# A change to a kernel

A Trainium2 kernel in raw Bass. Each change is traced through the code before it is run; then its result is given, and at the end why.

## The inputs

The reference program's inputs, by name, type and shape:

~~~text
x: float32 [1, 4096, 512]
ctx_1024: float32 [1, 3202, 512]
L0_attn_qk_w: float32 [512, 1024]
L0_attn_qk_b: float32 [1024]
L0_attn_lepe_w: float32 [3, 512, 512]
L0_attn_lepe_b: float32 [512]
L0_xattn_Wk: float32 [512, 512]
L0_xattn_Wv: float32 [512, 512]
L0_xattn_bv: float32 [512]
L0_xattn_Wq: float32 [512, 512]
L0_xattn_bq: float32 [512]
L0_xattn_Wo: float32 [512, 512]
L0_xattn_bo: float32 [512]
L0_ffn_w1: float32 [2048, 512]
L0_ffn_b1: float32 [2048]
L0_ffn_w2: float32 [512, 2048]
L0_ffn_b2: float32 [512]
~~~

## The kernel

This version passes the check below. Parts that the changes do not touch are left out, as marked.

~~~python
from contextlib import ExitStack
import concourse.bass as bass
from concourse import mybir
F32 = mybir.dt.float32
F16 = mybir.dt.float16
ALU = mybir.AluOpType
ACT = mybir.ActivationFunctionType
AX_X = mybir.AxisListType.X
P = 128
N, C, M, H = 4096, 512, 3202, 2048
T = 512
NB = N // T
SUB = T // P
CT = C // P
HT = H // P
KT = M // P
KX = M - KT * P
# ... lines 18 to 24 left out
WS = 32.0
SCALE = float(C) ** -0.5
HEAD = 32
# ... lines 28 to 30 left out
def build(nc, d):
    with ExitStack() as ctx:
# ... lines 33 to 35 left out
        def sem(name, owner):
            s = ctx.enter_context(nc.semaphore(name))
            heads.append((owner, s))
            return s
        def start(owner, eng):
            for who, s in heads:
                if who == owner:
                    eng.sem_inc(s, HEAD)
        bank = [ctx.enter_context(nc.psum_tensor(f"bank{i}", [P, 512], F32)) for i in range(8)]
        ident = sb("ident", P)
        ones = sb("ones", P)
        tail_k = sb("tail_k", CT * 2 * KX, F16)
        tail_v = sb("tail_v", C, F16)
        tail_bias = sb("tail_bias", KX)
# ... lines 50 to 66 left out
        arena = sb("arena", ARENA)
        class Carve:
# ... lines 69 to 78 left out
            def f16(self, *shape):
                n = 1
                for k in shape:
                    n *= k
                v = arena[:, self.at:self.at + (n + 1) // 2].bitcast(F16)[:, 0:n]
                self.at += (n + 1) // 2
                assert self.at <= ARENA, self.at
                return self.shaped(v, shape)
# ... lines 87 to 106 left out
        def row_of(name):
            return d[name].rearrange("(a n) -> a n", a=1).to_broadcast([P, C])
        def mm3(pe, out, w, x, first, last):
            pe.matmul(out, w[0], x[0], start=first, stop=False)
            pe.matmul(out, w[0], x[1], start=False, stop=False)
            return pe.matmul(out, w[1], x[0], start=False, stop=last)
        class Norm:
# ... lines 114 to 124 left out
            def vector_moments(self, dve, n, par, i):
# ... lines 126 to 136 left out
                nc.vector.tensor_tensor(ve[:, :], mv_v[:, :, 1], ve[:, :], ALU.add).then_inc(self.step, 1)
            def vector_rstd(self, dve, n):
# ... lines 139 to 146 left out
                nc.vector.tensor_scalar(r1[:, :], r1[:, :], -0.5, 1.5, ALU.mult, ALU.add).then_inc(self.step, 1)
# ... lines 148 to 157 left out
            def tensor_turn(self, pe, n, par):
                for s in range(SUB):
                    pe.wait_ge(self.xn_ready, HEAD + n * 4 + s + 1)
                    for j in range(CT):
                        last = pe.transpose(bank[4 + j][:, s * P:(s + 1) * P],
                                            self.xn[par][:, s, j * P:(j + 1) * P], ident[:, :])
                last.then_inc(self.turned, 1)
            def scalar_hi(self, act, n, par):
                act.wait_ge(self.turned, HEAD + n + 1)
                for j in range(CT):
                    nc.scalar.activation(self.xT[par][0][:, j, :], bank[4 + j][:, :], ACT.Copy).then_inc(self.hi, 1)
# ... lines 169 to 175 left out
        a_w = (a.f16(CT, C), a.f16(CT, C))
        a_x = [a.f32(SUB, C) for _ in range(2)]
        a_xn = [a.f32(SUB, C) for _ in range(2)]
        a_xT = [(a.f16(CT, T), a.f16(CT, T)) for _ in range(2)]
# ... lines 180 to 189 left out
        zeros16 = a.f16(512)
# ... lines 191 to 199 left out
        a_store = [sem(f"a_store{u}", "sp") for u in range(2)]
# ... lines 201 to 210 left out
        b_w = (top.f16(CT, C), top.f16(CT, C))
        b_lw = (top.f16(4 * CT, C), top.f16(4 * CT, C))
        raw_at = top.at
        b_lraw = top.f32(3 * CT, C)
        b_xT = (top.f16(CT, HALO), top.f16(CT, HALO))
        b_mix = Carve(top.at).f32(2, C)
        b_V = [None] * 4
        for k in (2, 3):
            b_V[k] = (top.f16(CT, PAIRS), top.f16(CT, PAIRS))
        under = Carve(raw_at + 2 * CT * C)
        for k in (0, 1):
            b_V[k] = (under.f16(CT, PAIRS), under.f16(CT, PAIRS))
# ... lines 223 to 226 left out
        f_sum = [b.f32(4 * C) for _ in range(2)]
# ... lines 228 to 245 left out
        b_lrow = b.f32(C)
# ... lines 247 to 250 left out
        f_signs = b.f16(4 * C)
        assert b.at <= A_END
        b_qwlo = sem("b_qwlo", "dve")
        b_qwhi = sem("b_qwhi", "act")
        b_qload = sem("b_qload", None)
        b_lowload = sem("b_lowload", None)
# ... lines 257 to 269 left out
        b_kvset = sem("b_kvset", "dve")
# ... lines 271 to 283 left out
        b_store = [sem(f"b_store{u}", "sp") for u in range(2)]
        kvc = Carve()
        kp = (kvc.f16(CT, KT * P), kvc.f16(CT, KT * P))
        vp = (kvc.f16(KT, C), kvc.f16(KT, C))
        s = Carve(kvc.at)
        s_A = (s.f16(CT, C), s.f16(CT, C))
        s_B = (s.f16(CT, C), s.f16(CT, C))
        s_ctxp = [(s.f16(CT, T), s.f16(CT, T)) for _ in range(2)]
        s_ctx0 = s.f32(CT, T)
        s_bvw = s.f32(4, P)
# ... lines 294 to 300 stand in the diff
        s_wload = sem("s_wload", None)
        s_vload = sem("s_vload", None)
        s_prod = sem("s_prod", "pe")
        s_hi = sem("s_hi", "act")
        s_lo = sem("s_lo", "dve")
        s_uwd = sem("s_uwd", "dve")
        s_tps = sem("s_tps", "pe")
        s_thi = sem("s_thi", "act")
        s_tlo = sem("s_tlo", "dve")
        s_tst = sem("s_tst", "sp")
        s_tbias = sem("s_tbias", "dve")
# ... lines 312 to 317 left out
        s_khi = sem("s_khi", "act")
        s_klo = sem("s_klo", "dve")
        s_vps = sem("s_vps", "pe")
        s_vhi = sem("s_vhi", "act")
        s_vlo = sem("s_vlo", "dve")
        s_bps = sem("s_bps", "pe")
        s_kbs = sem("s_kbs", "dve")
# ... lines 325 to 330 stand in the diff
        f_alpha = sem("f_alpha", "dve")
        c = Carve(kvc.at)
        c_S = c.f32(KT, T)
        c_xT = [(c.f16(CT, T), c.f16(CT, T))] * 2
# ... lines 335 to 340 stand in the diff
        c_mb = c_mx
        c_sum = c.f32(T)
        c_mcol = c.f32(SUB)
        c_mtile = c.f32(SUB)
        c_rinv = c.f32(SUB)
        c_den = c.f32(SUB)
        c_ts = c.f32(SUB, KX)
        c_tmax = c.f32(SUB)
        c_td = c.f32(SUB, KX)
        c_tp = c.f32(SUB, KX)
        c_tsum = c.f32(SUB)
        c_th = c.f16(SUB, KX)
        c_t3 = c.f32(SUB, 3 * KX)
        c_tT = c.f16(T)
# ... lines 355 to 362 left out
        c_max = sem("c_max", "dve")
        c_mt = sem("c_mt", "pe")
        c_mstep = sem("c_mstep", "dve")
        c_mps = sem("c_mps", "pe")
        c_mbd = sem("c_mbd", "dve")
        c_sub = sem("c_sub", "dve")
        c_exp = sem("c_exp", "act")
# ... lines 370 to 375 stand in the diff
        c_xb = sem("c_xb", "pool")
        c_x2 = sem("c_x2", "dve")
        c_store = [sem(f"c_store{u}", "sp") for u in range(2)]
        Cn = Norm("c", c_x, c_xn, c_xT, c_load)
        e = Carve()
        d_w1 = e.f16(CT, H)
        d_w2 = e.f16(HT, C)
# ... lines 383 to 386 left out
        d_xT = [(e.f16(CT, T), e.f16(CT, T))] * 2
        d_gh = e.f16(HT, T)
        d_gl = e.f16(HT, T)
# ... lines 390 to 405 left out
        d_store = [sem(f"d_store{u}", "sp") for u in range(2)]
        Dn = Norm("d", d_x, d_xn, d_xT, d_load)
        def after_a(eng):
            eng.wait_ge(a_kvdone, HEAD + 4 * NB)
            eng.wait_ge(a_krdone, HEAD + 4 * NB)
            for u in range(2):
                eng.wait_ge(a_store[u], HEAD + 16 * NB)
        def after_b(eng):
            eng.wait_ge(b_mev, HEAD + 8 * NB)
            eng.wait_ge(b_aps, HEAD + 4 * NB)
            eng.wait_ge(f_store, HEAD + 16 * NB)
            for u in range(2):
                eng.wait_ge(b_store[u], HEAD + 16 * NB // 2)
        CH = M // T
        def after_s(eng):
            eng.wait_ge(s_klo, HEAD + 4 * (CH + 1))
# ... lines 422 to 428 stand in the diff
            eng.wait_ge(c_add, HEAD + (KT - 1) * NB)
        block = ctx.enter_context(nc.Block())
        @block.sync
        def _(sp):
            start("sp", sp)
            def pair_loop(body):
                with sp.Fori(0, NB // 2 - 1) as i:
# ... lines 436 to 442 left out
            sp.dma_start(a_bias, row_of("bk_rope")).then_inc(a_wload, 16)
# ... lines 444 to 475 left out
                    sp.dma_start(b_xT[k], xT_v[k][:, :, bass.ds(n * T + EDGE - 1, HALO)]).then_inc(b_xT_load, 16)
            def pairs(v, n):
                return v[bass.ds(n, 1)].rearrange("b p h f -> (b p) h f")
            def load_b(n, u):
                sp.dma_start(b_cos[u], cosT_v[:, :, bass.ds(n * T, T)]).then_inc(b_load[u], 16)
                sp.dma_start(b_sin[u], sinT_v[:, :, bass.ds(n * T, T)]).then_inc(b_load[u], 16)
                sp.dma_start(b_x[u].rearrange("p (h e) c -> p h (e c)", h=2), pairs(xp_v, n)).then_inc(b_load[u], 16)
# ... lines 483 to 490 stand in the diff
                    if last and u == 0:
                        sp.wait_ge(b_wlo, HEAD + 4 * CT)
                        for k, name in enumerate(("xk", "xq")):
                            sp.dma_start(s_raw[k], rows(name)).then_inc(s_wload, 16)
                        sp.dma_start(s_bq[:, :], d["xbq"]).then_inc(s_wload, 16)
                        sp.dma_start(s_bv[:, :], d["xbv"]).then_inc(s_wload, 16)
                        sp.dma_start(attn_row[:, :], row_of("xbo")).then_inc(s_wload, 16)
# ... lines 498 to 511 left out
            def load_s(n, u):
                sp.dma_start(s_ctx[u], ctxT_v[:, :, bass.ds(n * T, T)]).then_inc(s_load[u], 16)
            load_s(0, 0)
            load_s(1, 1)
            with sp.Fori(0, CH // 2 - 1) as i:
# ... lines 517 to 519 left out
                load_s(2 * i + 3, 1)
            sp.wait_ge(s_prod, HEAD + 10)
            def load_c(n, u):
                sp.dma_start(c_x[u], one(x1_v, n)).then_inc(c_load[u], 16)
            load_c(0, 0)
            sp.wait_ge(s_clo, HEAD + 4 * (CH - 1))
            sp.dma_start(s_ctx[0][:, :, 0:M - CH * T], ctxT_v[:, :, CH * T:M]).then_inc(s_load[0], 16)
            sp.wait_ge(s_tlo, HEAD + 4)
# ... lines 528 to 533 stand in the diff
                    if not (last and u):
                        sp.wait_ge(c_store[1 - u], HEAD + 16 * (i + u))
                        load_c(n + 1, 1 - u)
                    if last and u:
                        sp.wait_ge(c_qk, HEAD + KT * NB)
                        sp.dma_start(d_x[0], one(x2_v, 0)).then_inc(d_load[0], 16)
                        signs = d["signs"].rearrange("(g w) p n -> w p g n", w=2)
                        sp.dma_start(d_w1, signs[0]).then_inc(d_wload, 16)
# ... lines 542 to 546 left out
            sp.dma_start(d_b2, row_of("b2")).then_inc(d_bload, 16)
# ... lines 548 to 563 left out
        def _(pool):
# ... lines 565 to 575 left out
            def mix_taps(j, step):
                g = [tile_of(b_lraw, tap * CT + j) for tap in range(3)]
                if step == 0:
                    pool.wait_ge(b_wload, 16)
                    nc.gpsimd.tensor_tensor(b_mix[:, 0, :], g[0], g[2], ALU.add).then_inc(b_mixed, 1)
# ... lines 581 to 584 left out
                if step == 2:
                    nc.gpsimd.tensor_tensor(g[1], b_mix[:, 0, :], g[1], ALU.add).then_inc(b_mixed, 1)
# ... lines 587 to 603 left out
            def add_xT(n):
                pool.wait_ge(b_xT_load, 32 * n + 32)
                pool.wait_ge(b_vd, HEAD + 2 * n)
                pool.wait_ge(b_vp, HEAD + 2 * n)
                nc.gpsimd.tensor_tensor(b_x32, b_xT[0], b_xT[1], ALU.add).then_inc(b_sum, 4)
            def transform(n, k):
                pool.wait_ge(b_sum, HEAD + 4 * n + 4)
                pool.wait_ge(b_vlo, HEAD + 4 * n + k - 1)
# ... lines 612 to 617 stand in the diff
                    n = 2 * i + u
                    pool.wait_ge(f_add, HEAD + n)
                    pool.dma_start(f_raw, d["ffn_w"][bass.ds(n, 1)].rearrange("g p n -> (g p) n")).then_inc(f_load, 16)
                    transform(n, 2)
                    pool.wait_ge(b_load[u], 48 * i + 48)
                    for t in range(SUB):
                        nc.gpsimd.tensor_tensor(b_x[u][:, t, :], b_x[u][:, t, :], b_lrow, ALU.add).then_inc(b_xb, 1)
                    pool.wait_ge(b_qdone, HEAD + 4 * n + 4)
# ... lines 626 to 633 left out
            after_s(pool)
            def body_c(i, last):
                for u in range(2):
                    n = 2 * i + u
                    pool.wait_ge(Cn.xn_ready, HEAD + 4 * n + 4)
                    for t in range(SUB):
                        nc.gpsimd.tensor_tensor(c_x[u][:, t, :], c_x[u][:, t, :], attn_row[:, :], ALU.add).then_inc(c_xb, 1)
                    pool.wait_ge(c_rs, HEAD + n)
                    for t in range(1, KT):
                        pool.wait_ge(c_exp, HEAD + KT * n + t + 1)
                        if t == 1:
                            nc.gpsimd.tensor_tensor(c_sum, c_S[:, 0, :], c_S[:, 1, :], ALU.add).then_inc(c_add, 1)
                        else:
                            pool.wait_ge(c_add, HEAD + (KT - 1) * n + t - 1)
                            nc.gpsimd.tensor_tensor(c_sum, c_sum, c_S[:, t, :], ALU.add).then_inc(c_add, 1)
            pair_loop(body_c)
            pool.wait_ge(d_bload, 16)
            def body_d(i, last):
                for u in range(2):
                    n = 2 * i + u
                    pool.wait_ge(Dn.xn_ready, HEAD + 4 * n + 4)
                    for t in range(SUB):
                        nc.gpsimd.tensor_tensor(d_x[u][:, t, :], d_x[u][:, t, :], d_b2, ALU.add).then_inc(d_xb, 1)
            pair_loop(body_d)
        @block.scalar
        def _(act):
# ... lines 660 to 667 left out
            for j in range(CT):
                nc.scalar.activation(a_w[0][:, j, :], a_wraw[:, j, :], ACT.Copy, scale=WS).then_inc(a_whi, 1)
            A.scalar_hi(act, 0, 0)
            A.scalar_sd(act, 1)
            def hi_of(out, src, scale, signal):
                nc.scalar.activation(out, src, ACT.Copy, scale=scale).then_inc(signal, 1)
            def taps_hi(j, k):
# ... lines 675 to 678 left out
                hi_of(tile_of(b_lw[0], k * CT + j), src, WS / 2 if k < 2 else WS, b_whi)
# ... lines 680 to 686 left out
            def body_a(i, last):
                for u in range(2):
                    n = 2 * i + u
                    more = not (last and u)
                    act_a(n, 2)
                    if more:
# ... lines 693 to 697 left out
                    if last and u:
                        act.wait_ge(b_qload, 16)
                        for j in range(CT):
                            hi_of(b_w[0][:, j, :], b_wraw[:, j, :], WS, b_qwhi)
# ... lines 702 to 704 left out
                    if more:
# ... lines 706 to 709 left out
            act.wait_ge(b_lowload, 32)
            def v_hi(n, k):
# ... lines 712 to 716 left out
                nc.scalar.activation(b_V[k][0], b_v32[k % 2], ACT.Copy).then_inc(b_vhi, 1)
            v_hi(0, 0)
            v_hi(0, 1)
            def body_b(i, last):
                for u in range(2):
                    n = 2 * i + u
                    for t in range(4):
# ... lines 724 to 727 left out
                        nc.scalar.activation(b_exp[t % 2], bank[t % 2][:, :], ACT.Exp, bias=b_bq[:, t:t + 1], scale=1 / WS)
                        nc.scalar.activation(b_relu[t % 2], bank[t % 2][:, :], ACT.Relu, bias=b_bq[:, t:t + 1],
                                             scale=1 / WS).then_inc(b_acts, 1)
# ... lines 731 to 742 left out
            for m in range(8):
                act.wait_ge(s_prod, HEAD + m + 1 + (m > 3))
                dst = s_A if m < 4 else s_B
                nc.scalar.activation(dst[0][:, m % 4, :], bank[m % 4][:, :], ACT.Copy, scale=WS).then_inc(s_hi, 1)
                if m == 3:
                    act.wait_ge(s_prod, HEAD + 5)
                    nc.scalar.activation(s_u[:, :, 0], bank[6][:, 0:4], ACT.Copy, scale=WS).then_inc(s_hi, 1)
            def ctx_hi(n, u, i, w):
                act.wait_ge(s_load[u], 16 * i + 16)
                act.wait_ge(s_vps, HEAD + 4 * n - 4)
                for j in range(CT):
                    nc.scalar.activation(s_ctxp[u][0][:, j, 0:w], s_ctx[u][:, j, 0:w], ACT.Copy).then_inc(s_chi, 1)
            def kprime_hi(n, w):
                for j in range(CT):
                    act.wait_ge(s_kps, HEAD + 4 * n + j + 1)
                    if w < T:
                        nc.scalar.activation(tail_k_v[:, j, 0:KX], bank[j][:, w:w + KX], ACT.Copy, scale=1 / WS)
                    nc.scalar.activation(kp[0][:, j, bass.ds(n * T, w)], bank[j][:, 0:w], ACT.Copy, scale=1 / WS).then_inc(s_khi, 1)
            def vprime_hi(n, nt):
                for q in range(nt):
                    act.wait_ge(s_vps, HEAD + 4 * n + q + 1)
                    nc.scalar.activation(vp[0][:, bass.ds(4 * n + q, 1), :].rearrange("p a c -> p (a c)"),
                                         bank[4 + q % 2][:, :], ACT.Copy, scale=1 / WS).then_inc(s_vhi, 1)
            ctx_hi(0, 0, 0, T)
            def body_s(i, last):
                for u in range(2):
                    n = 2 * i + u
                    kprime_hi(n, T)
                    ctx_hi(n + 1, 1 - u, i + u, M - CH * T if last and u else T)
                    vprime_hi(n, 4)
            with act.Fori(0, CH // 2 - 1) as i:
# ... lines 774 to 784 stand in the diff
                    act.wait_ge(c_qk, HEAD + KT * n + t + 1)
                    act.wait_ge(c_lo, HEAD + KT * n + t + 1 - KT)
                    act.wait_ge(c_add, HEAD + (KT - 1) * n + t + 1 - KT + (1 if t == 0 else 0))
                    nc.scalar.activation(c_S[:, t, :], bank[4 + t % 3][:, :], ACT.Identity,
                                         bias=key_bias[:, t:t + 1]).then_inc(c_s, 1)
            def exp(n, t):
                act.wait_ge(c_sub, HEAD + KT * n + t + 1)
                nc.scalar.activation(c_S[:, t, :], c_S[:, t, :], ACT.Exp, scale=SCALE).then_inc(c_exp, 1)
# ... lines 793 to 795 left out
            def body_c(i, last):
                for u in range(2):
                    n = 2 * i + u
                    more = not (last and u)
                    nxt, nn = (Cn, n + 1) if more else (Dn, 0)
                    for t in range(2, KT):
                        if t == 4:
                            act.wait_ge(c_tstep, HEAD + 7 * n + 4)
                            nc.scalar.activation(c_tp, c_td, ACT.Exp, scale=SCALE).then_inc(c_texp, 1)
                        if t == 7:
                            nxt.scalar_sd(act, nn)
                        if t == 11:
                            act.wait_ge(c_ttr, HEAD + n + 1)
                            nc.scalar.activation(c_tT[0:3 * KX, :], bank[5][0:3 * KX, :], ACT.Copy).then_inc(c_tTd, 1)
                        if t == 19:
                            if not more:
# ... lines 812 to 815 left out
                    if more:
# ... lines 817 to 821 left out
            def body_d(i, last):
                for u in range(2):
                    n = 2 * i + u
                    more = not (last and u)
                    for t in range(HT):
                        if more and t == 8:
# ... lines 828 to 830 left out
                        nc.scalar.activation(d_g[t % 2], bank[4 + t % 4][:, :], ACT.Gelu, bias=b1_col[:, t:t + 1],
                                             scale=alpha1[:, t:t + 1]).then_inc(d_gelu, 1)
                    if more:
# ... lines 834 to 836 left out
        def _(dve):
# ... lines 838 to 842 left out
            def lo_part(out, src, hi, scale):
                return nc.vector.scalar_tensor_tensor(out=out, in0=src, scalar=scale, in1=hi,
                                                      op0=ALU.mult, op1=ALU.subtract)
# ... lines 846 to 848 left out
            for j in range(CT):
                dve.wait_ge(a_whi, HEAD + j + 1)
                lo_part(a_w[1][:, j, :], a_wraw[:, j, :], a_w[0][:, j, :], WS).then_inc(a_wlo, 1)
            A.vector_lo(dve, 0, 0)
            def pre_a(n, t):
                dve.wait_ge(a_kps, HEAD + 4 * n + t + 1)
                dve.wait_ge(a_acts, HEAD + 4 * n + t - 1)
                nc.vector.scalar_tensor_tensor(out=a_pre[t % 2], in0=bank[t % 2][:, :], scalar=1 / WS,
                                               in1=a_bias, op0=ALU.mult, op1=ALU.add).then_inc(a_predone, 1)
            def elu_a(n, t):
                dve.wait_ge(a_acts, HEAD + 4 * n + t + 1)
                dve.wait_ge(a_kvdone, HEAD + 4 * n + t - 3)
                nc.vector.scalar_tensor_tensor(out=a_k[t], in0=a_exp[t % 2], scalar=1.0, in1=a_relu[t % 2],
                                               op0=ALU.min, op1=ALU.add).then_inc(a_kdone, 1)
            def rope_a(n, t):
                dve.wait_ge(a_rot, HEAD + 4 * n + t + 1)
                nc.vector.tensor_tensor(a_kr[t][:, 0:HALF], a_rc[t % 2][:, 0:HALF], a_rs[t % 2][:, 0:HALF], ALU.subtract)
                nc.vector.tensor_tensor(a_kr[t][:, HALF:C], a_rc[t % 2][:, HALF:C], a_rs[t % 2][:, HALF:C],
                                        ALU.add).then_inc(a_krdone, 1)
            def taps_lo(j, k):
                dve.wait_ge(b_whi, HEAD + 4 * j + (k + 2) % 4 + 1)
                src = (tile_of(b_lraw, CT + j), b_mix[:, 1, :], tile_of(b_lraw, j), tile_of(b_lraw, 2 * CT + j))[k]
                lo_part(tile_of(b_lw[1], k * CT + j), src, tile_of(b_lw[0], k * CT + j),
                        WS / 2 if k < 2 else WS).then_inc(b_wlo, 1)
# ... lines 873 to 877 left out
            def body_a(i, last):
                for u in range(2):
                    n = 2 * i + u
                    more = not (last and u)
                    if more:
# ... lines 883 to 887 left out
                    if more:
# ... lines 889 to 896 left out
                    if more:
# ... lines 898 to 901 left out
                    if more:
# ... lines 903 to 906 left out
                    if last and u:
                        dve.wait_ge(b_qload, 16)
                        for j in range(CT):
                            dve.wait_ge(b_qwhi, HEAD + j + 1)
                            lo_part(b_w[1][:, j, :], b_wraw[:, j, :], b_w[0][:, j, :], WS).then_inc(b_qwlo, 1)
# ... lines 912 to 914 left out
            nc.vector.memset(b_kv, 0.0).then_inc(b_kvset, 1)
            nc.vector.memset(b_km, 0.0).then_inc(b_kvset, 1)
            dve.wait_ge(b_kvset, HEAD + 2)
# ... lines 918 to 925 left out
            last.then_inc(b_kvset, 1)
            def transform(n, k):
                dve.wait_ge(b_sum, HEAD + 4 * n + 4)
                nc.vector.tensor_tensor(b_v32[k], d2, d1, (ALU.add, ALU.subtract)[k]).then_inc(b_vd, 1)
# ... lines 930 to 937 left out
            def gather(n, u, k):
# ... lines 939 to 944 left out
                    dve.wait_ge(b_aadd, HEAD + 4 * n + 4)
                signs = ((1, 1), (1, -1), (1, 0), (0, 1))[k // 2]
                for e in range(2):
                    if signs[e]:
                        tile = b_x[u][:, 2 * (k % 2) + e, :]
                        last_op = nc.vector.scalar_tensor_tensor(out=tile, in0=bank[CONV_BANKS[k]][:, :],
                                                                 scalar=signs[e] / WS, in1=tile, op0=ALU.mult,
# ... lines 952 to 960 stand in the diff
                    dve.wait_ge(b_load[u], 48 * i + 48)
                    dve.wait_ge(b_zps, HEAD + n)
                    dve.wait_ge(b_mpool, HEAD + n)
                    for t in range(4):
                        if t == 2:
                            v_lo(n, 2)
                        dve.wait_ge(b_acts, HEAD + 4 * n + t + 1)
                        nc.vector.scalar_tensor_tensor(out=b_q[:, t, :], in0=b_exp[t % 2], scalar=1.0, in1=b_relu[t % 2],
                                                       op0=ALU.min, op1=ALU.add).then_inc(b_qdone, 1)
# ... lines 970 to 977 left out
                    nc.vector.tensor_tensor(b_qr[:, 2:4, :], b_oc, b_es, ALU.add).then_inc(b_rope, 1)
# ... lines 979 to 981 left out
                    nc.vector.tensor_scalar(b_den, bank[6][:, 0:SUB * NH].rearrange("p (s h) -> p s h", s=SUB), 1e-6,
                                            None, ALU.add).then_inc(b_zstep, 1)
# ... lines 984 to 989 left out
                    for t in range(SUB):
# ... lines 991 to 995 left out
                        if t == 1:
                            dve.wait_ge(f_abs, HEAD + n + 1)
                            dve.wait_ge(f_add, HEAD + n - 1)
                            nc.vector.tensor_tensor(f_sum[u], f_sum[u], f_raw, ALU.add).then_inc(f_add, 1)
                        dve.wait_ge(b_tstep, HEAD + 4 * n + t + 1)
                        nc.vector.tensor_tensor(b_x[u][:, t, :], b_x[u][:, t, :], b_t[t % 2], ALU.add).then_inc(b_aadd, 1)
# ... lines 1002 to 1013 left out
            for m in range(8):
                dve.wait_ge(s_hi, HEAD + m + 1 + (m > 3))
                dst = s_A if m < 4 else s_B
                lo_part(dst[1][:, m % 4, :], bank[m % 4][:, :], dst[0][:, m % 4, :], WS).then_inc(s_lo, 1)
                if m == 3:
                    dve.wait_ge(s_hi, HEAD + 5)
                    lo_part(s_u[:, :, 1], bank[6][:, 0:4], s_u[:, :, 0], WS).then_inc(s_lo, 1)
                    for j in range(4):
                        last = nc.vector.tensor_scalar(s_uw[:, j, :], ones[:, :], bank[6][:, j:j + 1], None, ALU.mult)
# ... lines 1023 to 1028 left out
            nc.vector.tensor_tensor(attn_row[:, :], bank[7][:, :], attn_row[:, :], ALU.add).then_inc(f_alpha, 1)
            def ctx_lo(n, u, w):
                for j in range(CT):
                    dve.wait_ge(s_chi, HEAD + 4 * n + j + 1)
                    nc.vector.tensor_tensor(s_ctxp[u][1][:, j, 0:w], s_ctx[u][:, j, 0:w], s_ctxp[u][0][:, j, 0:w],
                                            ALU.subtract).then_inc(s_clo, 1)
            def kprime_lo(n, w):
                for j in range(CT):
                    dve.wait_ge(s_khi, HEAD + 4 * n + j + 1)
                    if w < T:
                        lo_part(tail_k_v[:, j, KX:2 * KX], bank[j][:, w:w + KX], tail_k_v[:, j, 0:KX], 1 / WS)
                    lo_part(kp[1][:, j, bass.ds(n * T, w)], bank[j][:, 0:w], kp[0][:, j, bass.ds(n * T, w)],
                            1 / WS).then_inc(s_klo, 1)
            def vprime_lo(n, nt):
                for q in range(nt):
                    dve.wait_ge(s_vhi, HEAD + 4 * n + q + 1)
# ... lines 1045 to 1054 stand in the diff
                    last = nc.vector.tensor_scalar(key_bias[:, bass.ds(4 * n + q, 1)], s_kb[:, q:q + 1], 1 / WS, None,
                                                   ALU.mult)
                last.then_inc(s_kbs, 1)
            ctx_lo(0, 0, T)
            def body_s(i, last):
                for u in range(2):
                    n = 2 * i + u
                    kprime_lo(n, T)
                    ctx_lo(n + 1, 1 - u, M - CH * T if last and u else T)
                    bias(n, 4)
                    vprime_lo(n, 4)
            with dve.Fori(0, CH // 2 - 1) as i:
                body_s(i, False)
# ... lines 1068 to 1082 stand in the diff
                    dve.wait_ge(c_s, HEAD + KT * n + t + 1)
                    if t == 1:
                        nc.vector.tensor_tensor(c_mx, c_S[:, 0, :], c_S[:, 1, :], ALU.max).then_inc(c_max, 1)
                    else:
                        dve.wait_ge(c_max, HEAD + (KT - 1) * n + t - 1)
                        nc.vector.tensor_tensor(c_mx, c_mx, c_S[:, t, :], ALU.max).then_inc(c_max, 1)
                dve.wait_ge(c_tsc, HEAD + n + 1)
                nc.vector.tensor_reduce(c_ts, bank[5][:, 0:SUB * 2 * KX].rearrange("p (s h k) -> p s k h", s=SUB, h=2),
                                        AX_X, ALU.add).then_inc(c_tstep, 1)
                dve.wait_ge(c_tstep, HEAD + 7 * n + 1)
                nc.vector.tensor_tensor(c_ts, c_ts,
                                        tail_bias[:, :].rearrange("p (o k) -> p o k", o=1).to_broadcast([P, SUB, KX]),
                                        ALU.add).then_inc(c_tstep, 1)
                dve.wait_ge(c_tstep, HEAD + 7 * n + 2)
                nc.vector.tensor_reduce(c_tmax, c_ts, AX_X, ALU.max).then_inc(c_tstep, 1)
                dve.wait_ge(c_mt, HEAD + n + 1)
                nc.vector.tensor_reduce(c_mtile, bank[7][:, :].rearrange("p (s k) -> p s k", s=SUB), AX_X,
# ... lines 1100 to 1107 left out
                nc.vector.tensor_tensor(c_td, c_ts,
                                        c_mcol.rearrange("p (s o) -> p s o", o=1).to_broadcast([P, SUB, KX]),
# ... lines 1110 to 1115 left out
            def split(n, t):
                dve.wait_ge(c_exp, HEAD + KT * n + t + 1)
                dve.wait_ge(c_pv, HEAD + KT * n + t - RING + 1)
                nc.vector.tensor_copy(c_ph[t % RING], c_S[:, t, :]).then_inc(c_hi, 1)
                dve.wait_ge(c_hi, HEAD + KT * n + t + 1)
                nc.vector.tensor_tensor(c_pl[t % RING], c_S[:, t, :], c_ph[t % RING], ALU.subtract).then_inc(c_lo, 1)
# ... lines 1122 to 1125 left out
            def tail(n):
# ... lines 1127 to 1129 left out
                nc.vector.tensor_copy(c_t3[:, :, 0:KX], c_th)
                nc.vector.tensor_copy(c_t3[:, :, KX:2 * KX], c_th)
                nc.vector.tensor_tensor(c_t3[:, :, 2 * KX:3 * KX], c_tp, c_th, ALU.subtract).then_inc(c_tstep, 1)
                nc.vector.tensor_reduce(c_tsum, c_tp, AX_X, ALU.add).then_inc(c_tstep, 1)
            def finish(n, u):
                dve.wait_ge(c_rs, HEAD + n + 1)
                dve.wait_ge(c_tstep, HEAD + 7 * n + 7)
                nc.vector.tensor_tensor(c_den, bank[6][:, 0:SUB], c_tsum, ALU.add).then_inc(c_ri, 1)
                dve.wait_ge(c_ri, HEAD + 2 * n + 1)
                nc.vector.reciprocal(c_rinv, c_den).then_inc(c_ri, 1)
# ... lines 1140 to 1148 stand in the diff
                    n = 2 * i + u
                    more = not (last and u)
                    nxt, nn, npar, ni = (Cn, n + 1, 1 - u, i + u) if more else (Dn, 0, 0, 0)
                    for t in range(2, KT + 1):
                        if t < KT:
                            sub(t)
                        split(n, t - 1)
                        if t == 5:
# ... lines 1157 to 1162 left out
                    if more:
# ... lines 1164 to 1168 left out
            def body_d(i, last):
                for u in range(2):
                    n = 2 * i + u
                    more = not (last and u)
                    for t in range(HT):
# ... lines 1174 to 1181 left out
                        if more and t == 7:
                            Dn.vector_stats(dve, n + 1, 1 - u, i + u)
                            Dn.vector_xn(1 - u)
                    if more:
                        Dn.vector_lo(dve, n + 1, 0)
                    dve.wait_ge(d_xb, HEAD + 4 * n + 4)
                    for q in range(SUB):
# ... lines 1189 to 1191 left out
                        nc.vector.tensor_tensor(d_x[u][:, q, :], d_t[q % 2], d_x[u][:, q, :], ALU.add).then_inc(d_out, 1)
            pair_loop(body_d)
        @block.tensor
        def _(pe_block):
# ... lines 1196 to 1207 left out
            def k_tile(n, u, t):
                pe_block.wait_ge(a_predone, HEAD + 4 * n + t - 1)
                for j in range(CT):
                    last = mm3(pe, bank[t % 2][:, :],
# ... lines 1212 to 1226 left out
            def body_a(i, last):
                for u in range(2):
                    n = 2 * i + u
                    more = not (last and u)
                    k_tile(n, u, 2)
                    if more:
# ... lines 1233 to 1236 left out
                    if more:
# ... lines 1238 to 1240 left out
                    if more:
# ... lines 1242 to 1244 left out
            def conv(n, k):
# ... lines 1246 to 1251 left out
                for j in range(CT):
                    last = mm3(pe, bank[CONV_BANKS[k]][:, :],
# ... lines 1254 to 1265 left out
            pe_block.wait_ge(b_qwlo, HEAD + CT)
            pe_block.wait_ge(a_predone, HEAD + 4 * NB)
            def body_b(i, last):
                for u in range(2):
                    n = 2 * i + u
                    pe_block.wait_ge(b_xT_load, 32 * n + 32)
                    for t in range(4):
                        pe_block.wait_ge(b_acts, HEAD + 4 * n + t - 1)
                        for j in range(CT):
                            mm = mm3(pe, bank[t % 2][:, :], [b_w[h][:, j, t * P:(t + 1) * P] for h in range(2)],
# ... lines 1276 to 1280 left out
                    pe_block.wait_ge(b_kvset, HEAD + 3)
# ... lines 1282 to 1321 left out
            for t in range(HT):
                mm = pe.matmul(bank[5][:, t:t + 1], f_sum[0][:, t * P:(t + 1) * P], ones[:, 0:1], start=True, stop=True)
            mm.then_inc(f_aps, 1)
            for k in range(4):
                mm = pe.matmul(bank[4][:, :], ones[:, :], f_sum[1][:, k * C:(k + 1) * C], start=k == 0, stop=k == 3)
            mm.then_inc(f_aps, 1)
            pe_block.wait_ge(s_lo, HEAD + 9)
            def k_chunk(n, u, w):
                pe_block.wait_ge(s_clo, HEAD + 4 * n + 4)
                for j in range(CT):
                    pe_block.wait_ge(s_klo, HEAD + 4 * n + j - 3)
                    for q in range(CT):
                        mm = mm3(pe, bank[j][:, 0:w], [s_A[h][:, q, j * P:(j + 1) * P] for h in range(2)],
                                 [s_ctxp[u][h][:, q, 0:w] for h in range(2)], q == 0, q == CT - 1)
                    mm.then_inc(s_kps, 1)
            def v_chunk(n, u, nt):
                pe_block.wait_ge(s_kbs, HEAD + 2 * n)
                for t in range(nt):
                    for q in range(CT):
                        pe.matmul(bank[6][:, 2 * t:2 * t + 2], s_ctxp[u][0][:, q, t * P:(t + 1) * P], s_u[:, q, :],
                                  start=q == 0, stop=False)
                        mm = pe.matmul(bank[6][:, 2 * t:2 * t + 2], s_ctxp[u][1][:, q, t * P:(t + 1) * P], s_u[:, q, :],
                                       start=False, stop=q == CT - 1)
                mm.then_inc(s_bps, 1)
                for t in range(nt):
                    pe_block.wait_ge(s_vlo, HEAD + 4 * n + t - 1)
                    for q in range(CT):
                        mm = mm3(pe, bank[4 + t % 2][:, :], [s_ctxp[u][h][:, q, t * P:(t + 1) * P] for h in range(2)],
                                 [s_B[h][:, q, :] for h in range(2)], q == 0, q == CT - 1)
                    mm.then_inc(s_vps, 1)
            pe_block.wait_ge(f_alpha, HEAD + 3)
            with pe_block.Fori(0, CH // 2) as i:
                for u in range(2):
# ... lines 1355 to 1376 stand in the diff
                    if t >= 3:
                        pe_block.wait_ge(c_s, HEAD + KT * n + t - 2)
                    for j in range(CT):
                        mm = mm3(pe, bank[4 + t % 3][:, :], [kp[h][:, j, t * P:(t + 1) * P] for h in range(2)],
                                 [c_xT[0][h][:, j, :] for h in range(2)], j == 0, j == CT - 1)
                    mm.then_inc(c_qk, 1)
                pe_block.wait_ge(c_s, HEAD + KT * n + KT - 2)
                for q in range(SUB):
                    o = q * 2 * KX
                    for j in range(CT):
                        if j == CT - 1:
                            for k in range(CT):
                                pe.matmul(bank[5][:, o:o + KX], c_xT[0][1][:, k, q * P:(q + 1) * P],
                                          tail_k_v[:, k, 0:KX], start=False, stop=False)
                        mm = pe.matmul(bank[5][:, o:o + 2 * KX], c_xT[0][0][:, j, q * P:(q + 1) * P],
                                       tail_k_v[:, j, :], start=j == 0, stop=j == CT - 1)
                mm.then_inc(c_tsc, 1)
            def turn_max(n):
                pe_block.wait_ge(c_max, HEAD + (KT - 1) * (n + 1))
                for q in range(SUB):
                    mm = pe.transpose(bank[7][:, q * P:(q + 1) * P], c_mx[:, q * P:(q + 1) * P], ident[:, :])
                mm.then_inc(c_mt, 1)
            def spread_max(n):
                pe_block.wait_ge(c_mstep, HEAD + 3 * n + 3)
                for q in range(SUB):
                    mm = pe.matmul(bank[7][:, q * P:(q + 1) * P], ones[:, :], c_diag[:, q, :], start=True, stop=True)
                mm.then_inc(c_mps, 1)
            def pv(n, t):
                pe_block.wait_ge(c_lo, HEAD + KT * n + t + 1)
                for q in range(SUB):
                    if t == 0:
# ... lines 1408 to 1413 stand in the diff
                for q in range(SUB):
                    mm = pe.matmul(bank[6][:, q:q + 1], c_sum[:, q * P:(q + 1) * P], ones[:, 0:1], start=True, stop=True)
                mm.then_inc(c_rs, 1)
# ... lines 1417 to 1422 stand in the diff
                    more = not (last and u)
                    for t in range(KT - HELD):
                        if t == 5:
                            pe_block.wait_ge(c_tstep, HEAD + 7 * n + 6)
                            for q in range(SUB):
                                mm = pe.transpose(bank[5][0:3 * KX, q * P:(q + 1) * P], c_t3[:, q, :], ident[:, :])
                            mm.then_inc(c_ttr, 1)
                        if t == 12:
                            if more:
                                Cn.tensor_turn(pe_block, n + 1, 0)
                            else:
                                Dn.tensor_turn(pe_block, 0, 0)
                        pv(n, t)
                        if t == 11:
                            pe_block.wait_ge(c_tTd, HEAD + n + 1)
                            for q in range(SUB):
                                pe.matmul(bank[q][:, :], c_tT[0:3 * KX, q * P:(q + 1) * P], tail_v[0:3 * KX, :],
                                          start=False, stop=False)
# ... lines 1441 to 1457 stand in the diff
            def body_d(i, last):
                for u in range(2):
                    n = 2 * i + u
                    more = not (last and u)
                    def ffn2(t):
                        pe_block.wait_ge(d_glo, HEAD + HT * n + t + 1)
                        if t == 0:
                            pe_block.wait_ge(c_x2, HEAD + 4 * NB)
# ... lines 1466 to 1475 left out
                    for t in range(HT + LAG):
# ... lines 1477 to 1484 left out
                        if more and t == HT + 1:
# ... lines 1486 to 1490 left out
def kernel(x, ctx_1024, L0_attn_qk_w, L0_attn_qk_b, L0_attn_lepe_w, L0_attn_lepe_b, L0_xattn_Wk, L0_xattn_Wv,
# ... lines 1492 to 1509 left out
    arrays = {
# ... lines 1511 to 1514 left out
        "lepe_w": cont(np.reshape(L0_attn_lepe_w, (3 * C, C))), "lepe_b": cont(L0_attn_lepe_b),
# ... lines 1516 to 1531 left out
~~~

## The check

Each version is built for the chip and then run in the instruction-level simulator with its race detector on. The run must end, and the outputs must be finite and agree with the reference within bounds. A version can fail by a data race, a semaphore race, a deadlock, NaN or inf, wrong values, a read of memory that it has not written, or a refusal by the build. The simulator fills memory that was never written with NaN and refuses most reads of bytes that still belong to an earlier tile. The race detector takes semaphore waits and drains, with what follows from them, as order. Queue order serves between TensorE's matmuls and transposes, except in the row-tile case below; on another engine it does not order a compute instruction's write after an earlier compute instruction's read, whatever the distance. It also counts as data races, when nothing orders them, two engines on one PSUM bank and 32-partition quadrant, reads included; two matmuls from different row tiles of one tiling mode into one bank and quadrant; and two Pool instructions in which different Q7 cores both read or both write the same 16 partitions, the cores being counted from each operand's start partition. A wait on an engine's compute instruction covers its earlier compute instructions. Most reads of SBUF or PSUM bytes last written under another tensor's name are refused, padding included.

## Change 1, to the kernel above

~~~diff
--- before.py
+++ after.py
@@ -294,7 +294,6 @@
         s_uw = s.f32(4, P)
         s_u = s.f16(4, 2)
         s_kb = s.f32(4)
-        s_tv = (s.f16(C), s.f16(C))
         assert s.at <= raw_at
         s_raw = [Carve(raw_at + 2048 * k).f32(CT, C) for k in range(4)]
         s_ctx = [s_ctx0, Carve(raw_at + 8192).f32(CT, T)]
@@ -325,6 +324,7 @@
         f_load = sem("f_load", None)
         f_sign = sem("f_sign", "act")
         f_abs = sem("f_abs", "act")
+        f_zero = sem("f_zero", "pool")
         f_add = sem("f_add", "dve")
         f_store = sem("f_store", "act")
         f_aps = sem("f_aps", "pe")
@@ -335,6 +335,7 @@
         c_x = [c.f32(SUB, C) for _ in range(2)]
         c_xn = [c.f32(SUB, C)] * 2
         c_ph = [c.f16(T) for _ in range(RING)]
+        s_tv = [ph[:, 0:C] for ph in c_ph[0:2]]
         c_diag = Carve(c.at).f32(SUB, P)
         c_pl = [c.f16(T) for _ in range(RING)]
         c_mx = c.f32(T)
@@ -370,6 +371,7 @@
         c_hi = sem("c_hi", "dve")
         c_lo = sem("c_lo", "dve")
         c_pv = sem("c_pv", "pe")
+        c_out = sem("c_out", "pe")
         c_add = sem("c_add", "pool")
         c_rs = sem("c_rs", "pe")
         c_ri = sem("c_ri", "dve")
@@ -422,7 +424,7 @@
             eng.wait_ge(s_vlo, HEAD + KT)
             eng.wait_ge(s_kbs, HEAD + 2 * (CH + 1))
             eng.wait_ge(s_tlo, HEAD + 4)
-            eng.wait_ge(s_tst, HEAD + 48)
+            eng.wait_ge(s_tbias, HEAD + 1)
             eng.wait_ge(f_alpha, HEAD + 3)
         def after_scores(eng):
             eng.wait_ge(c_lo, HEAD + KT * NB)
@@ -483,8 +485,8 @@
             load_xT(0)
             after_a(sp)
             sp.dma_start(b_bq, d["bq_rope"]).then_inc(b_lowload, 16)
+            sp.dma_start(b_lrow, row_of("lepe_b")).then_inc(b_lowload, 16)
             load_b(0, 0)
-            sp.dma_start(b_lrow, row_of("lepe_b")).then_inc(b_lowload, 16)
             def body_b(i, last):
                 for u in range(2):
                     n = 2 * i + u
@@ -528,6 +530,7 @@
             for k, part in enumerate((0, 1, 0)):
                 sp.dma_start(tail_v[k * KX:(k + 1) * KX, :], s_tv[part][0:KX, :]).then_inc(s_tst, 16)
             after_s(sp)
+            sp.wait_ge(s_tst, HEAD + 48)
             def body_c(i, last):
                 for u in range(2):
                     n = 2 * i + u
@@ -612,6 +615,9 @@
                 left, right = ((d0, d2), (d3, d1))[k - 2]
                 nc.gpsimd.tensor_tensor(b_v32[k % 2], left, right, ALU.subtract).then_inc(b_vp, 1)
             add_xT(0)
+            pool.wait_ge(b_qwlo, HEAD + CT)
+            for u in range(2):
+                nc.gpsimd.memset(f_sum[u], 0.0).then_inc(f_zero, 1)
             pool.wait_ge(b_lowload, 32)
             def body_b(i, last):
                 for u in range(2):
@@ -774,11 +780,12 @@
                 body_s(i, False)
             body_s(CH // 2 - 1, True)
             kprime_hi(CH, P)
-            vprime_hi(CH, 1)
-            act.wait_ge(s_tps, HEAD + 1)
-            nc.scalar.activation(s_tv[0][0:KX, :], bank[5][0:KX, :], ACT.Copy, scale=1 / WS).then_inc(s_thi, 1)
             Cn.scalar_sd(act, 0)
             Cn.scalar_hi(act, 0, 0)
+            act.wait_ge(s_vps, HEAD + KT)
+            nc.scalar.activation(vp[0][:, KT - 1, :], bank[0][:, :], ACT.Copy, scale=1 / WS).then_inc(s_vhi, 1)
+            act.wait_ge(s_tps, HEAD + 1)
+            nc.scalar.activation(s_tv[0][0:KX, :], bank[2][0:KX, :], ACT.Copy, scale=1 / WS).then_inc(s_thi, 1)
             after_s(act)
             def evac_scores(n):
                 for t in range(KT):
@@ -952,9 +959,7 @@
                                                                  op1=ALU.add)
                 last_op.then_inc(b_mev, 1)
             transforms(0)
-            for u in range(2):
-                nc.vector.memset(f_sum[u], 0.0).then_inc(b_kvset, 1)
-            dve.wait_ge(b_kvset, HEAD + 5)
+            dve.wait_ge(f_zero, HEAD + 2)
             def body_b(i, last):
                 for u in range(2):
                     n = 2 * i + u
@@ -1045,10 +1050,10 @@
                     tile = bass.ds(4 * n + q, 1)
                     lo_part(vp[1][:, tile, :].rearrange("p a c -> p (a c)"), bank[4 + q % 2][:, :],
                             vp[0][:, tile, :].rearrange("p a c -> p (a c)"), 1 / WS).then_inc(s_vlo, 1)
-            def bias(n, nt):
+            def bias(n, nt, sums=bank[6]):
                 dve.wait_ge(s_bps, HEAD + n + 1)
                 for q in range(nt):
-                    last = nc.vector.tensor_reduce(s_kb[:, q:q + 1], bank[6][:, 2 * q:2 * q + 2], AX_X, ALU.add)
+                    last = nc.vector.tensor_reduce(s_kb[:, q:q + 1], sums[:, 2 * q:2 * q + 2], AX_X, ALU.add)
                 last.then_inc(s_kbs, 1)
                 dve.wait_ge(s_kbs, HEAD + 2 * n + 1)
                 for q in range(nt):
@@ -1068,15 +1073,16 @@
             body_s(CH // 2 - 1, True)
             Cn.vector_moments(dve, 0, 0, 0)
             kprime_lo(CH, P)
-            bias(CH, 1)
-            vprime_lo(CH, 1)
-            dve.wait_ge(s_thi, HEAD + 1)
-            lo_part(s_tv[1][0:KX, :], bank[5][0:KX, :], s_tv[0][0:KX, :], 1 / WS).then_inc(s_tlo, 4)
-            dve.wait_ge(s_tps, HEAD + 2)
-            nc.vector.tensor_copy(tail_bias[:, :], bank[6][:, 0:KX]).then_inc(s_tbias, 1)
             Cn.vector_rstd(dve, 0)
             Cn.vector_xn(0)
             Cn.vector_lo(dve, 0, 0)
+            dve.wait_ge(s_vhi, HEAD + KT)
+            lo_part(vp[1][:, KT - 1, :], bank[0][:, :], vp[0][:, KT - 1, :], 1 / WS).then_inc(s_vlo, 1)
+            bias(CH, 1, bank[1])
+            dve.wait_ge(s_thi, HEAD + 1)
+            lo_part(s_tv[1][0:KX, :], bank[2][0:KX, :], s_tv[0][0:KX, :], 1 / WS).then_inc(s_tlo, 4)
+            dve.wait_ge(s_tps, HEAD + 2)
+            nc.vector.tensor_copy(tail_bias[:, :], bank[3][:, 0:KX]).then_inc(s_tbias, 1)
             after_s(dve)
             def maximum(n):
                 for t in range(1, KT):
@@ -1140,9 +1146,14 @@
                 dve.wait_ge(c_ri, HEAD + 2 * n + 2)
                 dve.wait_ge(c_xb, HEAD + 4 * n + 4)
                 for q in range(SUB):
+                    if q < SUB - 1:
+                        dve.wait_ge(c_out, HEAD + (SUB - 1) * n + q + 1)
+                    else:
+                        dve.wait_ge(c_pv, HEAD + KT * n + KT)
                     nc.vector.scalar_tensor_tensor(out=c_x[u][:, q, :], in0=bank[q][:, :], scalar=c_rinv[:, q:q + 1],
                                                    in1=c_x[u][:, q, :], op0=ALU.mult, op1=ALU.add).then_inc(c_x2, 1)
             maximum(0)
+            dve.wait_ge(s_tst, HEAD + 48)
             first(0)
             def body_c(i, last):
                 for u in range(2):
@@ -1355,22 +1366,26 @@
                     k_chunk(2 * i + u, u, T)
                     v_chunk(2 * i + u, u, 4)
             k_chunk(CH, 0, P + KX)
-            v_chunk(CH, 0, 1)
-            pe_block.wait_ge(s_vlo, HEAD + KT - 1)
+            pe_block.wait_ge(s_vlo, HEAD + 4 * CH)
+            pe_block.wait_ge(s_kbs, HEAD + 2 * CH)
+            Cn.tensor_turn(pe_block, 0, 0)
+            pe_block.wait_ge(s_klo, HEAD + 4 * CH + 4)
             for q in range(CT):
-                mm = mm3(pe, bank[5][0:KX, :], [s_ctxp[0][h][:, q, P:P + KX] for h in range(2)],
+                mm = mm3(pe, bank[0][:, :], [s_ctxp[0][h][:, q, 0:P] for h in range(2)],
+                         [s_B[h][:, q, :] for h in range(2)], q == 0, q == CT - 1)
+            mm.then_inc(s_vps, 1)
+            for q in range(CT):
+                pe.matmul(bank[1][:, 0:2], s_ctxp[0][0][:, q, 0:P], s_u[:, q, :], start=q == 0, stop=False)
+                mm = pe.matmul(bank[1][:, 0:2], s_ctxp[0][1][:, q, 0:P], s_u[:, q, :], start=False, stop=q == CT - 1)
+            mm.then_inc(s_bps, 1)
+            for q in range(CT):
+                mm = mm3(pe, bank[2][0:KX, :], [s_ctxp[0][h][:, q, P:P + KX] for h in range(2)],
                          [s_B[h][:, q, :] for h in range(2)], q == 0, q == CT - 1)
             mm.then_inc(s_tps, 1)
             pe_block.wait_ge(s_uwd, HEAD + 1)
-            pe_block.wait_ge(s_kbs, HEAD + 2 * CH + 2)
             for q in range(CT):
-                mm = pe.matmul(bank[6][:, 0:KX], s_uw[:, q, :], s_ctx[0][:, q, P:P + KX], start=q == 0, stop=q == CT - 1)
+                mm = pe.matmul(bank[3][:, 0:KX], s_uw[:, q, :], s_ctx[0][:, q, P:P + KX], start=q == 0, stop=q == CT - 1)
             mm.then_inc(s_tps, 1)
-            pe_block.wait_ge(s_vlo, HEAD + KT)
-            pe_block.wait_ge(s_tlo, HEAD + 4)
-            pe_block.wait_ge(s_tbias, HEAD + 1)
-            Cn.tensor_turn(pe_block, 0, 0)
-            after_s(pe_block)
             def scores(n):
                 pe_block.wait_ge(Cn.lo, HEAD + 4 * n + 4)
                 for t in range(KT):
@@ -1408,6 +1423,8 @@
                         pe_block.wait_ge(c_x2, HEAD + 4 * n + q - 3)
                     mm = mm3(pe, bank[q][:, :], [r[t % RING][:, q * P:(q + 1) * P] for r in (c_ph, c_pl)],
                              [vp[h][:, t, :] for h in range(2)], t == 0, t == KT - 1)
+                    if t == KT - 1 and q < SUB - 1:
+                        mm.then_inc(c_out, 1)
                 mm.then_inc(c_pv, 1)
             def sums(n):
                 pe_block.wait_ge(c_add, HEAD + (KT - 1) * (n + 1))
@@ -1417,6 +1434,8 @@
             scores(0)
             turn_max(0)
             spread_max(0)
+            after_s(pe_block)
+            pe_block.wait_ge(s_tst, HEAD + 48)
             def body_c(i, last):
                 for u in range(2):
                     n = 2 * i + u
@@ -1441,17 +1460,17 @@
                     if more:
                         scores(n + 1)
                     pv(n, KT - 4)
+                    if more:
+                        turn_max(n + 1)
                     pv(n, KT - 3)
                     if more:
-                        turn_max(n + 1)
+                        spread_max(n + 1)
                     pv(n, KT - 2)
-                    if more:
-                        spread_max(n + 1)
-                    pv(n, KT - 1)
                     pe_block.wait_ge(c_s, HEAD + KT * n + KT + (KT if more else 0))
                     if not more:
                         pe_block.wait_ge(Dn.lo, HEAD + 4)
                     sums(n)
+                    pv(n, KT - 1)
             pair_loop(body_c)
             pe_block.wait_ge(d_wload, 32)
             pe_block.wait_ge(c_ri, HEAD + 2 * NB)
~~~

### Trace

**Step 1. The hunks in order.**
- `s_tv` leaves the `s` carve and becomes views of `c_ph[0]` and `c_ph[1]`.
- New semaphores: `f_zero` (pool), `c_out` (pe).
- `after_s` waits `s_tbias` instead of `s_tst`.
- The `b_lrow` DMA moves ahead of `load_b(0, 0)`.
- `sp` gains an `s_tst` wait after `after_s`.
- Pool zeroes `f_sum` after `b_qwlo`; DVE loses those memsets and waits `f_zero`.
- ACT runs `scalar_sd`/`scalar_hi` before the last V tile; that tile is read from bank 0, the V tail from bank 2.
- DVE reorders likewise; bias is read from bank 1, `tail_bias` from bank 3.
- `finish` waits `c_out` per q, then `c_pv`.
- `first(0)` follows an `s_tst` wait.
- PE turns block 0 early, uses banks 0 to 3 for the tail, and drops `after_s` until after `spread_max(0)`.
- `turn_max`, `spread_max` and `sums` move ahead of later `pv` calls.

**Step 2. Addresses.** `kp` and `vp` take 12800 words each, so `kvc.at` = 25600. The `s` carve adds 2048+2048+4096+2048+512+512+4+4 and ends at 36872. `c_S` covers 25600 to 38400, `c_xT` 38400 to 40448, `c_x` 40448 to 44544, `c_xn` 44544 to 46592, and `c_ph[0:2]` 46592 to 47104. So `c_S` covers the live `s` buffers, while `c_xT`, `c_xn` and the new `s_tv` can only meet `s_raw` or `s_ctx[1]`.

**Step 3. Does the new `s_tv` or the early `c_xn` overwrite a live `s_ctx[1]`?** Its last readers are `ctx_hi(5)` and `ctx_lo(5)`. PE's `k_chunk(6)` waits `s_clo` 28, which follows both. DVE reaches `vector_xn` only after `kprime_lo(CH)` has waited `s_khi`, itself after `s_kps` of chunk 6. ACT writes `s_tv` after `s_vps` 25, later still. `s_raw` was released by `s_prod` before `load_c`. Ordered by semaphores, not by queue alone.

**Step 4. Who overwrites `s_tv` next?** `split` writes `c_ph[t % RING]` on DVE. The DMAs read `s_tv` after `s_tlo` 4; `lo_part` waits `s_thi`, so both halves are written. DVE's `s_tst` wait of HEAD + 48 sits before `first(0)`. `maximum(0)` writes `c_diag`, which starts at `c.at` after `c_ph` and so lies over `c_pl`. Width is C = T = 512, legal.

**Step 5. Prologue on PE, banks.** After `k_chunk(6)`, `s_vlo` 24 frees banks 4 and 5 (each lo follows its hi), and `s_kbs` 12 frees bank 6 after six biases of two increments. `tensor_turn` then writes banks 4 to 7. `s_klo` 28 frees banks 0 to 3, tail columns included, because the tail `lo_part` precedes each increment. Bank 0 is then written: `s_vps` becomes 25, ACT waits 25, `s_vhi` 25, DVE waits 25. Bank 1: `s_bps` 7 against `HEAD + n + 1` with n = 6. Bank 2: `s_tps` 1, then `s_thi`. Bank 3: `s_tps` 2. At each moment PE is in a bank that no reader holds.

**Step 6. Can this order deadlock?** ACT: `kprime_hi`, `scalar_sd`, `scalar_hi` (needs turned 1), then V. DVE: moments, `kprime_lo`, rstd, xn, lo, then V. PE: turn (needs xn), `s_klo`, tail. Each wait points to something earlier on another queue; no cycle.

**Step 7. Is dropping `after_s` before `scores(0)` unsafe?** `scores` waits `Cn.lo` 4, so banks 4 to 7 have been read. It reads `kp` and `tail_k`, both covered by `s_klo` 28. The danger is ACT writing `c_S` over `s_ctxp`, `s_B`, `s_uw` and `s_ctx[0]` while PE reads them. ACT's `after_s` waits `s_tbias` 1, which follows `s_tps` 2, the last of those matmuls. `key_bias` is ready at `s_kbs` 14. DVE reads `tail_bias` after its own `s_tbias` wait.

**Step 8. `pv(0, 0)` into banks 0 to 3.** PE's later `after_s` covers the reads: bank 0 by `s_vlo` 25, bank 1 by `s_kbs` 14, bank 2 by `s_tlo` 4, bank 3 by `s_tbias`. `tail_v` is covered by `s_tst` 48.

**Step 9. `sums` before the last `pv`.** `c_rs` no longer implies complete banks 0 to 3. `finish` replaces that: n = 0, q = 0, 1, 2 wait `c_out` 1, 2, 3; n = 3 waits 10, 11, 12; n = 7 waits 22, 23, 24. The increments are three per block on matmul t = 24. q = 3 waits `c_pv` 25(n+1). The Trainium skill's TensorE page says matmuls complete in program order, so each increment covers its bank's sum. DVE reads bank q while PE writes q+1, a different bank. The next block's t = 0 waits `c_x2` 4n+q−3, which for block n+1 is the q-th evacuation.

**Step 10. Bank 6.** `sums` waits for all of `c_s` up to 25(n+2) while more blocks remain, so ACT is out of bank 6. `c_den` is read before `c_x2`, which `pv(n+1, 0)` awaits before the next turn. For the last block the `Dn.lo` wait stands before `sums`, and `c_ri` before phase d.

**Step 11. Does moving `pv(24)` behind `c_s` and `Dn.lo` form a cycle?** `split(24)` needs only `c_pv` 25n+25−RING. Score evacuation needs `c_lo` and `c_add`, neither of which needs `pv(24)`. `after_scores` waits `c_lo` and `c_add` only. The four lines under `if not more:` on ACT are left out.

**Step 12. Earlier `turn_max` and `spread_max`.** `c_diag` covers 512 words, so it shares `c_pl[0]` and `c_pl[1]`. In the earlier code `spread_max` already preceded `pv(24)`, so 24 % RING is not 0 or 1. Now it also precedes `pv(23)`, which would matter only if 23 % RING were 1 or 0: RING of 11, 22 or 23. With 11, `c_pl` would end at 52224 words and `c_mx` and `c_sum` at 53248, the whole 208 KiB, before `ident` or `ones`. That cannot fit. `pv(22)` still precedes `spread_max`, so a wait for it can be met. The DVE lines of the `c_diag` write are left out.

**Step 13. `f_sum` on Pool.** `memset` into SBUF is legal there. `b_qwlo` HEAD + 4 follows the last `b_wraw` read; Pool's earlier lines, where a phase-a wait would stand, are left out. Both memsets start at the same partition, so each Q7 core meets only its own partitions. DVE's first addition follows `f_zero` HEAD + 2. PE waits `b_kvset` only to 3, which three increments still give. `b_lowload` totals 32 in either order.

**Step 14. Weighing.** No fault is found in the printed lines. The riskiest new access is `finish` reading banks 0 to 3 after an early `c_rs`, closed by the `c_out` wait and by `dve.wait_ge(c_pv, HEAD + KT * n + KT)`. The remaining doubt lies in left-out waits around Pool's phase-a exit and the `c_diag` write. The forecast is a pass.

Verdict before the run: it passes the check (chance of passing: 81 in 100).

### Result

The version passed the check.

## Why change 1 passed

A near version failed with a data race:

~~~text
RaceCondition: Single-core race (core 0)
WRITE(arena) without proper synchronization with prior op READ(arena) which is DVE instruction #333, but this WRITE is only synchronized with DVE instructions through #330.
Prior Instruction I-4165 : DVE TensorScalarPtr wait:S[b_qwhi]>=33 out=[dt.float16@arena_set+63488:[[102480, 128], [1, 512]]] in=[dt.float32@arena_set:[[51240, 128], [1, 512]], 32, dt.float16@arena_set+61440:[[102480, 128], [1, 512]]] op0=AluOpType.mult reverse0=False op1=AluOpType.subtract reverse1=False apply_transpose=False is_tensor_scalar_addr=False is_scalar_tensor_tensor=True is_tensor_tensor_scan=False negate_second_output=False  update:S[b_qwlo]++1
[cut]
~~~

From that version to this one:

~~~diff
--- before.py
+++ after.py
@@ -616,4 +616,5 @@
                 nc.gpsimd.tensor_tensor(b_v32[k % 2], left, right, ALU.subtract).then_inc(b_vp, 1)
             add_xT(0)
+            pool.wait_ge(b_qwlo, HEAD + CT)
             for u in range(2):
                 nc.gpsimd.memset(f_sum[u], 0.0).then_inc(f_zero, 1)
~~~

The place most easily broken is the zeroing of `f_sum`, moved from DVE to Pool. Pool reaches it straight after `add_xT(0)`, whose printed waits are `b_xT_load`, `b_vd` and `b_vp` at HEAD for n = 0. None covers the end of DVE's phase a. There DVE's `lo_part(b_w[1][:, j, :], b_wraw[:, j, :], b_w[0][:, j, :], WS).then_inc(b_qwlo, 1)` still reads `b_wraw`, float32 arena words from 0.

`pool.wait_ge(b_qwlo, HEAD + CT)` is the only line that differs in the near version. Without it the run reported a write to `arena` ordered only through DVE #330, against a read by #333. That read waits for `b_qwhi` 33, HEAD + 1, so it is j = 0, and it increments `b_qwlo`. The writer is cut; it is likely the memset of `f_sum[0]`. With the line, Pool waits for 36, all four reads.

Before the change the memsets stood on DVE, after `dve.wait_ge(b_kvset, HEAD + 2)`, a wait on later DVE instructions that covered those reads.

The deciding rule comes from the check: waits give order, and a wait on an engine's compute instruction covers its earlier compute instructions. The architecture page agrees that engines run in parallel unless a semaphore stands between them.

On a chip. No chip run of this version is shown, and a pass in the simulator leaves that open.

The trace in hindsight. The forecast was right. Step 13 decided it: "`b_qwlo` HEAD + 4 follows the last `b_wraw` read" is the order the near run lacked, though step 14 ranked `finish` as riskier.

Step 11 is false in "needs only `c_pv` 25n+25−RING": `split` also waits for `c_exp` and `c_hi` at HEAD + 25n + 25.

Step 12 is false in "RING of 11, 22 or 23": 24 % 23 is 1, so its own exclusion leaves 11 and 22.

Steps 4 and 12 rested on left-out lines for the write of `c_diag`, step 11 for ACT's `if not more:` lines, step 13 for Pool's exit from phase a. The pass settles these for the simulator.

To carry over. When a memset moves to another engine, find which waits ordered the old engine's earlier reads of those bytes, and check that the new engine waits for the last of those reads.
